# Cells phase of the message passing: arena layout, one-time zeroing of padding rows, and fewer semaphore waits on the tensor engine

A Trainium2 kernel in raw Bass, reviewed for correctness before it was run.

## The reference

~~~python
import numpy as np
import jax
import jax.numpy as jnp
def _softmax(x, axis=-1):
    return jax.nn.softmax(x, axis=axis)
def _gelu(x):
    return jax.nn.gelu(x, approximate=True)
def _silu(x):
    return jax.nn.silu(x)
def _sigmoid(x):
    return jax.nn.sigmoid(x)
def _layernorm(x, axis=-1, eps=1e-05):
    m = jnp.mean(x, axis=axis, keepdims=True)
    v = jnp.var(x, axis=axis, keepdims=True)
    return (x - m) / jnp.sqrt(v + eps)
def _scatter_add(tgt, idx, src, axis=0):
    return tgt.at[idx].add(src)
def _segment_sum(src, seg, n):
    return jax.ops.segment_sum(src, seg, n)
kernel_name = 'mk_gnn_preln_d2_gnn_r16_b816f7'
def setup_inputs(seed: int=0):
    np.random.seed(seed)
    _w = jnp.asarray
    def _rec_inputs():
        import jax
        import jax.numpy as jnp
        _gk = jax.random.key(seed)
        x = -0.000202 + 1 * jax.random.normal(jax.random.fold_in(_gk, 1), (6250, 128), jnp.float32)
        _s = jax.random.randint(jax.random.fold_in(_gk, 2), (100000,), 0, 6250, jnp.int32)
        _d = jax.random.randint(jax.random.fold_in(_gk, 3), (100000,), 0, 6250, jnp.int32)
        _loop = jnp.arange(6250, dtype=jnp.int32)
        src = jnp.concatenate([_s, _d, _loop])
        dst = jnp.concatenate([_d, _s, _loop])
        _o = jnp.argsort(dst, stable=True)
        src = src[_o]
        dst = dst[_o]
        return (x, src, dst)
    x, src, dst = _rec_inputs()
    def _L0_gnn_setup():
        import jax, jax.numpy as jnp
        import numpy as np
        N = 3125
        E = 50000
        D = 128
        L = 2
        EPS = 1e-05
        def _layer_norm(y, g, b):
            mu = jnp.mean(y, axis=-1, keepdims=True)
            var = jnp.mean((y - mu) ** 2, axis=-1, keepdims=True)
            return (y - mu) * jax.lax.rsqrt(var + EPS) * g + b
        key = jax.random.key(seed)
        ks = jax.random.split(key, 16)
        x = jax.random.normal(ks[0], (N, D), dtype=jnp.float32)
        edge_index = jax.random.randint(ks[1], (2, E), 0, N, dtype=jnp.int64)
        s = 1.0 / np.sqrt(D)
        s2 = 1.0 / np.sqrt(2 * D)
        return {'x': x, 'edge_index': edge_index, 'W_enc': jax.random.normal(ks[2], (D, D), jnp.float32) * s, 'b_enc': jnp.zeros((D,), jnp.float32), 'msg_W1': jax.random.normal(ks[3], (L, D, 2 * D), jnp.float32) * s2, 'msg_b1': jnp.zeros((L, D), jnp.float32), 'msg_W2': jax.random.normal(ks[4], (L, D, D), jnp.float32) * s, 'msg_b2': jnp.zeros((L, D), jnp.float32), 'upd_W': jax.random.normal(ks[5], (L, D, 2 * D), jnp.float32) * s2, 'upd_b': jnp.zeros((L, D), jnp.float32), 'ln_g': jnp.ones((L, D), jnp.float32), 'ln_b': jnp.zeros((L, D), jnp.float32), 'W_out': jax.random.normal(ks[6], (D, D), jnp.float32) * s, 'b_out': jnp.zeros((D,), jnp.float32)}
    _L0_gnn_all = _L0_gnn_setup()
    _L0_gnn_in = {k: v for k, v in _L0_gnn_all.items() if k in ('W_enc', 'b_enc', 'msg_W1', 'msg_b1', 'msg_W2', 'msg_b2', 'upd_W', 'upd_b', 'ln_g', 'ln_b', 'W_out', 'b_out')}
    del _L0_gnn_all
    def _L1_gnn_setup():
        import jax, jax.numpy as jnp
        import numpy as np
        NUM_LAYERS = 3
        HIDDEN = 128
        N_NODES = 3125
        N_EDGES = 37500
        key = jax.random.key(seed)
        ks = jax.random.split(key, 5)
        x = jax.random.normal(ks[0], (N_NODES, HIDDEN), dtype=jnp.float32)
        edge_index = jax.random.randint(ks[1], (2, N_EDGES), 0, N_NODES, dtype=jnp.int32)
        scale = 1.0 / np.sqrt(HIDDEN)
        Wl = jax.random.uniform(ks[2], (NUM_LAYERS, HIDDEN, HIDDEN), jnp.float32, -scale, scale)
        bl = jnp.zeros((NUM_LAYERS, HIDDEN), dtype=jnp.float32)
        Wr = jax.random.uniform(ks[3], (NUM_LAYERS, HIDDEN, HIDDEN), jnp.float32, -scale, scale)
        return {'x': x, 'edge_index': edge_index, 'Wl': Wl, 'bl': bl, 'Wr': Wr}
    _L1_gnn_all = _L1_gnn_setup()
    _L1_gnn_in = {k: v for k, v in _L1_gnn_all.items() if k in ('Wl', 'bl', 'Wr')}
    del _L1_gnn_all
    return {'x': x, 'src': src, 'dst': dst, 'L0_gnn_W_enc': _L0_gnn_in['W_enc'], 'L0_gnn_b_enc': _L0_gnn_in['b_enc'], 'L0_gnn_msg_W1': _L0_gnn_in['msg_W1'], 'L0_gnn_msg_b1': _L0_gnn_in['msg_b1'], 'L0_gnn_msg_W2': _L0_gnn_in['msg_W2'], 'L0_gnn_msg_b2': _L0_gnn_in['msg_b2'], 'L0_gnn_upd_W': _L0_gnn_in['upd_W'], 'L0_gnn_upd_b': _L0_gnn_in['upd_b'], 'L0_gnn_ln_g': _L0_gnn_in['ln_g'], 'L0_gnn_ln_b': _L0_gnn_in['ln_b'], 'L0_gnn_W_out': _L0_gnn_in['W_out'], 'L0_gnn_b_out': _L0_gnn_in['b_out'], 'L1_gnn_Wl': _L1_gnn_in['Wl'], 'L1_gnn_bl': _L1_gnn_in['bl'], 'L1_gnn_Wr': _L1_gnn_in['Wr']}
def reference(x, src, dst, L0_gnn_W_enc, L0_gnn_b_enc, L0_gnn_msg_W1, L0_gnn_msg_b1, L0_gnn_msg_W2, L0_gnn_msg_b2, L0_gnn_upd_W, L0_gnn_upd_b, L0_gnn_ln_g, L0_gnn_ln_b, L0_gnn_W_out, L0_gnn_b_out, L1_gnn_Wl, L1_gnn_bl, L1_gnn_Wr):
    import jax
    import jax.numpy as jnp
    def _L0_gnn_ref(x, edge_index, W_enc, b_enc, msg_W1, msg_b1, msg_W2, msg_b2, upd_W, upd_b, ln_g, ln_b, W_out, b_out):
        import jax, jax.numpy as jnp
        import numpy as np
        N = 3125
        E = 50000
        D = 128
        L = 2
        EPS = 1e-05
        def _layer_norm(y, g, b):
            mu = jnp.mean(y, axis=-1, keepdims=True)
            var = jnp.mean((y - mu) ** 2, axis=-1, keepdims=True)
            return (y - mu) * jax.lax.rsqrt(var + EPS) * g + b
        h = x @ W_enc.T + b_enc
        row, col = (edge_index[0], edge_index[1])
        n_layers = msg_W1.shape[0]
        for l in range(n_layers):
            m = jnp.concatenate([h[row], h[col]], axis=-1)
            m = jax.nn.relu(m @ msg_W1[l].T + msg_b1[l])
            m = m @ msg_W2[l].T + msg_b2[l]
            agg = jax.ops.segment_sum(m, col, num_segments=h.shape[0])
            upd = jnp.concatenate([h, agg], axis=-1) @ upd_W[l].T + upd_b[l]
            h = _layer_norm(h + upd, ln_g[l], ln_b[l])
        return h @ W_out.T + b_out
    def _L1_gnn_ref(x, edge_index, Wl, bl, Wr):
        import jax, jax.numpy as jnp
        import numpy as np
        NUM_LAYERS = 3
        HIDDEN = 128
        N_NODES = 3125
        N_EDGES = 37500
        src = edge_index[0]
        dst = edge_index[1]
        n = x.shape[0]
        deg = jax.ops.segment_sum(jnp.ones(src.shape[0], dtype=x.dtype), dst, num_segments=n)
        inv_deg = (1.0 / jnp.maximum(deg, 1.0))[:, None]
        h = x
        for i in range(NUM_LAYERS):
            agg = jax.ops.segment_sum(h[src], dst, num_segments=n) * inv_deg
            h = agg @ Wl[i].T + bl[i] + h @ Wr[i].T
            if i < NUM_LAYERS - 1:
                h = jax.nn.relu(h)
        return h
    edge_index = jnp.stack([src, dst])
    h = jnp.maximum(_layernorm(x, axis=-1), 0.0)
    x = x + _L0_gnn_ref(h, edge_index, L0_gnn_W_enc, L0_gnn_b_enc, L0_gnn_msg_W1, L0_gnn_msg_b1, L0_gnn_msg_W2, L0_gnn_msg_b2, L0_gnn_upd_W, L0_gnn_upd_b, L0_gnn_ln_g, L0_gnn_ln_b, L0_gnn_W_out, L0_gnn_b_out)
    h = jnp.maximum(_layernorm(x, axis=-1), 0.0)
    x = x + _L1_gnn_ref(h, edge_index, L1_gnn_Wl, L1_gnn_bl, L1_gnn_Wr)
    return x
_drawn_inputs = setup_inputs
def setup_inputs(seed=0):
    import zlib
    import numpy as np
    out = dict(_drawn_inputs(seed))
    spreads = {'L0_gnn_b_enc': (0.0, 0.1),
     'L0_gnn_msg_b1': (0.0, 0.1),
     'L0_gnn_msg_b2': (0.0, 0.1),
     'L0_gnn_upd_b': (0.0, 0.8),
     'L0_gnn_ln_g': (1.0, 0.2),
     'L0_gnn_ln_b': (0.0, 0.1),
     'L0_gnn_b_out': (0.0, 0.1),
     'L1_gnn_bl': (0.0, 0.1)}
    factors = {}
    for name, (base, spread) in spreads.items():
        noise = np.random.default_rng([zlib.crc32(name.encode()), seed]).standard_normal(out[name].shape)
        drawn = base * np.exp(spread * noise) if base else spread * noise
        out[name] = jnp.asarray(drawn.astype(out[name].dtype))
    for name, factor in factors.items():
        out[name] = (out[name] * factor).astype(out[name].dtype)
    return out
~~~

## The kernel before

This version passed the check below.

Parts that the change does not touch are left out, as marked.

~~~python
from contextlib import ExitStack
import concourse.bass as bass
from concourse import mybir
F32 = mybir.dt.float32
BF16 = mybir.dt.bfloat16
F16 = mybir.dt.float16
I32 = mybir.dt.int32
U8 = mybir.dt.uint8
F32R = mybir.dt.float32r
ALU = mybir.AluOpType
ACT = mybir.ActivationFunctionType
AX = mybir.AxisListType.X
N = 6250
E = 206250
D = 128
P = 125
NT = N // P
ET = E // P
PAIRS = ET // 2
L0 = 2
L1 = 3
EPS = 1e-5
PARTS = 3
ROW = PARTS * D
CP = 2
CROW = CP * D
TOP = 14
LP = 2
STACKED = 96
W = D + 1
CELL = 128
GROUP = 4
PAIRED = NT // 2
BODY = 2 * NT // GROUP
FIRST = [0, NT // GROUP]
LAST = [(NT - 1) // GROUP, BODY - 1]
RING = 5
MARKED = [4, 4, 4, 4, 4, 5]
BATCH = len(MARKED)
MARKS = 3
BEGIN = [sum(MARKED[:n]) for n in range(BATCH + 1)]
KEPT = 25
KEPT_BUFFERS = 4
CHUNKS = 2 * NT // KEPT
WIDE = 112
SAMPLE = 33
RG = 4
RK = 10
COLS = RG * RK
BOTH = 2 * COLS
SORTS = NT // 2
FORE = RK // 2
IDLE_STATS = 40
WIN = 128 * RK
GW = 32
KS = (NT + 3) // 4
HALVES = [list(range(0, 6)), list(range(6, KS))]
SPARE = KS - 1
SPARE_J = 3
BAND = GW // 2
FULL = NT // 4
VISIT = [len(ks) for ks in HALVES]
SLOT = [0, 1, 2, 0, 1, 2, 3]
SPAN = [3, 4]
CELL_RING = 4
LEAD = 8
PAY = 30
KW = 14
TURNED = KS * RG
TURN_TO = 64
FOLD = NT // 4 * 2
MAGIC = 1.5 * 2.0 ** 23
assert ET % SAMPLE == 0 and BODY % RING == 0 and 4 * FULL + 2 == NT and KS == FULL + 1
assert NT * P == N and ET * P == E and NT % 2 == 0 and ET % 2 == 0
ENC, MSG, UPD_H, UPD_M, OUT, LIN_L, LIN_R = 0, 1, 5, 7, 9, 10, 13
NW = 16
CONSTANTS = 31
B_1, B_UPD, B_OUT, B_LIN = 0, 2, 4, 5
NB = 8
C_B2, C_G, C_B, C_ENC = 0, L0, 2 * L0, 3 * L0
NC = 3 * L0 + 1
LOADS = NW + L0 + NC + NB
PB = 5
TB = 10
NB_LOOPS = NT // TB
assert NB_LOOPS * TB == NT and TB % 2 == 0 and TB % PB == 0
DUOS = NT // 2
PER = TB // 2
TURN, MULT, SPLIT, LOW, TABLE = PER + 1, PER + 2, PER + 3, PER + 4, 2 * PER + 3
# ... lines 90 to 107 left out
def build(nc, x, src, dst, W_enc, b_enc, msg_W1, msg_b1, msg_W2, msg_b2, upd_W, upd_b, ln_g, ln_b,
          W_out, b_out, Wl, bl, Wr, out):
    with ExitStack() as ctx:
        def sb(name, shape, dt=F32):
            return ctx.enter_context(nc.sbuf_tensor(name, shape, dt))
        def sem(name):
            return ctx.enter_context(nc.semaphore(name))
        table_dram = [nc.dram_tensor(f"table_{n}", [N, CROW], F16, kind="Internal").ap() for n in "ab"]
        sums_dram = [nc.dram_tensor(f"sums_{u}", [N + P, W], F32, kind="Internal").ap() for u in range(2)]
        rows_dram = nc.dram_tensor("rows_of_h", [N, LP * D], F16, kind="Internal").ap()
        nodes_dram = nc.dram_tensor("nodes_of_h", [N, D], F32, kind="Internal").ap()
        far_dram = nc.dram_tensor("rows_far", [N, CROW], F16, kind="Internal").ap()
        cells_dram = nc.dram_tensor("cells_kept", [PAIRED, 128, 2 * NT * 126], F16, kind="Internal").ap()
        slots_dram = [nc.dram_tensor(f"slots_turned_{n}", [NT + 2, KS, RG * CELL], dt, kind="Internal").ap() for n, dt in (("from", F16), ("to", U8))]
        regroup_dram = nc.dram_tensor("slots_regrouped", [128, 2, RG, NT * KS], BF16, kind="Internal").ap()
        stack_dram = nc.dram_tensor("rows_stacked", [RG * GW, NT, CROW], F16, kind="Internal").ap()
        Hf = sb("Hf", [128, (NT + 1) * D])
        Hs = Hf[0:P, :].rearrange("p (t d) -> p t d", d=D)
        H = Hs[:, 1:NT + 1, :]
        AGGf = sb("AGGf", [128, (NT + 1) * W])
        AGGs = AGGf[0:P, :].rearrange("p (t d) -> p t d", d=W)
        AGG = AGGs[:, 1:NT + 1, :]
# ... lines 130 to 132 left out
        TAB = tabf[0:P, :].bitcast(BF16).rearrange("p (n t c d) -> p n t c d", n=2, t=NT, c=PARTS)
        TABQ = tabf[:, 0:NT * 2 * D].bitcast(F16).rearrange("p (n t e) -> p n t e", n=2, t=NT)
        TABH = tabf[0:P, 0:NT * 2 * D].bitcast(F16).rearrange("p (n t c d) -> p n t c d", n=2, t=NT, c=CP)
        TABL = tabf[0:P, 0:NT * LP * D // 2].bitcast(F16).rearrange("p (t c d) -> p t c d", t=NT, c=LP)
# ... lines 137 to 139 left out
        GSUM = [tabf[0:P, u * NT * D:(u + 1) * NT * D].rearrange("p (t d) -> p t d", d=D) for u in range(2)]
        HT = Hf.rearrange("p (t d) -> p t d", d=D)[:, 1:NT + 1, 0:P]
        X = tabf[0:P, NT * 2 * D:NT * 3 * D].rearrange("p (t d) -> p t d", d=D)
        XT = tabf[:, NT * 2 * D:NT * 3 * D].rearrange("p (t d) -> p t d", d=D)[:, :, 0:P]
# ... lines 144 to 171 left out
        ident_bf = sb("ident_bf", [128, 128], BF16)
        ident_h = sb("ident_h", [128, 128], F16)
        growth = sb("growth", [128, 3])
        unscale = sb("unscale", [128, L0])
# ... lines 176 to 183 left out
        to_slots = sb("to_slots", [128, RG, NT + 1, KS], BF16)
        row32 = sb("row32", [CP * GW, 1])
        colg = sb("colg", [128, 126], BF16)
        ovidx = sb("ovidx", [128, PAIRED + 1], I32)
        ovto = sb("ovto", [128, NT])
        ovcur = sb("ovcur", [128, 2], I32)
        ovrow = sb("ovrow", [128, LP * D], F16)
        ovone = sb("ovone", [128, 2, 126], F16)
        lo = sb("lo", [1, RG * (NT + 2)])
        loi = sb("loi", [1, RG * (NT + 2)], I32)
        placed = sb("placed", [128, 2])
        missing = sb("missing", [1, 2])
        missingi = sb("missingi", [1, 1], I32)
        arena_words = 11808
        STAGE_WORDS = PB * 2 * D * 4 + 4 * 128
        arena = sb("arena", [128, arena_words])
        kept_words = KEPT * 126 // 2
        KEPT_AT = 4 * 128
        assert KEPT_AT + KEPT_BUFFERS * kept_words <= arena_words and CHUNKS % KEPT_BUFFERS == 0
        def carver(memory, words):
            at = [0]
            def carve(shape, dt=F32):
                n = 1
                for k in shape[1:]:
                    n *= k
                size = (n + 1) // 2 if dt in (BF16, F16) else n
                a = memory[0:shape[0], at[0]:at[0] + size]
                at[0] += size
# ... lines 212 to 242 left out
        earlier = carve([P, 2, P])
        nearl = carve([P, 2])
        wsel = carve([P, 2, 2])
        rows = carve([P, 2, 2, CP, D], F16)
        part = carve([P, 2, 2, D])
        msum = carve([P, 2, W])
        msg = carve([P, 2, W])
        carve = carver(arena, arena_words)
        toN = [carve([P, n * RG * CELL], F16) for n in SPAN]
        toB = [carve([STACKED, n * RG * CELL], F16) for n in SPAN]
        toE = [carve([128, n, RG, GW]) for n in SPAN]
        cur = carve([STACKED, 2, RG, D], F16)
        ovrows = carve([128, CP, D], F16)
        carve = carver(arena[:, STAGE_WORDS:], arena_words - STAGE_WORDS)
        slist = [[None, None], [None, None]]
        for n in range(2):
            slist[0][n] = [carve([128, 4 * RG * CELL], F16), carve([CP * GW, RG * CELL]).bitcast(U8)]
        msgs = carve([128, CELL_RING, RG, W + 1])
        carve = carver(tabf[:, NT * 2 * D:2 * half], 2 * half - NT * 2 * D)
        stack_in = [carve([CP * GW, RG, D], F16) for _ in range(2)]
        for n in range(2):
            slist[1][n] = [carve([128, 4 * RG * CELL], F16), carve([CP * GW, RG * CELL]).bitcast(U8)]
        carve = carver(arena, arena_words)
        oneE = carve([128, MARKS, max(MARKED) * GROUP, 2, 126], BF16)
        cells = carve([128, RING, GROUP, 126], F16)
        curS2 = carve([128, 2 * NT, 2, 2], BF16)
        kept = [arena[:, KEPT_AT + n * kept_words:KEPT_AT + (n + 1) * kept_words].bitcast(F16) for n in range(KEPT_BUFFERS)]
        carve = carver(Hf, NT * D)
        one_cell = carve([128, 2, COLS, NT], BF16)
        payload = carve([128, BOTH, PAY], BF16)
        one_slot1 = carve([128, COLS, CELL], BF16)
        carve = carver(AGGf, NT * W)
        one_slot0 = carve([128, COLS, CELL], BF16)
        ranks_bf = carve([128, 2, RG, RK * NT], BF16)
        prod = carve([128, COLS, NT], BF16)
# ... lines 278 to 331 left out
        psum = ctx.enter_context(nc.psum_tensor("psum", [128, 8, 512], F32))
# ... lines 333 to 521 left out
        def window(eng, at, u, g):
            start = eng.value_load(loi[0:1, at], min_val=0, max_val=E - WIN)
            c = u * COLS + g * RK
            for n, ends in enumerate((src, dst)):
                eng.dma_start(win[:, n, c:c + RK], ends[bass.ds(start, WIN)].rearrange("(p t) -> p t", p=128)).then_inc(o_win, 16)
        def sort_sp(sp, load_weights):
            def windows(at):
# ... lines 529 to 573 left out
        def sort_pe(pe, prepare_weights):
# ... lines 575 to 579 left out
            m.then_inc(o_nless, 1)
            def ranks(n, u, starting=False):
                pe.wait_ge(o_cell, n + 1)
                if not starting:
# ... lines 584 to 603 left out
            def overflow(m):
# ... lines 605 to 612 left out
                o.then_inc(o_ovr, 1)
            def fill(n, u, starting=False):
                pe.wait_ge(o_slot, n + 1)
                if not starting:
# ... lines 617 to 621 left out
                m.then_inc(o_perm, 1)
            def turn(m, starting=False):
                pe.wait_ge(o_S, m * 2 + 2)
                if not starting:
                    pe.wait_ge(o_ST, m)
                for u in range(2):
                    t = pe.transpose(psTurn[0:128, u * CELL // 2:(u + 1) * CELL // 2].bitcast(BF16), Sb[:, u].rearrange("p a k g -> p (a k g)"),
# ... lines 629 to 679 left out
        def sort_act(act, prepare_weights):
            def totals(n, u, starting=False):
                act.wait_ge(o_tot, n + 1)
                if not starting:
                    act.wait_ge(o_rank, n * 2 - 2)
                act.copy(rtot[:, u], psTot[:, 0:RG * NT].rearrange("p (g c) -> p g c", g=RG)).then_inc(o_totc, 1)
            def copy_ranks(n, u, starting=False):
                for h in range(2):
                    act.wait_ge(o_rank, n * 2 + (h + 1))
# ... lines 689 to 691 left out
            def store(m, v, at, tiles, stored):
                act.wait_ge(o_turn, m + 1)
                if stored is not None:
                    act.wait_ge(o_store[v], stored)
                turned = psTurn[:, 0:CELL].bitcast(BF16).rearrange("p (u e) -> p u e", u=2)
                act.copy(STb[:, v], turned[0:TURNED])
                act.copy(STu[TURN_TO:TURN_TO + TURNED, v], turned[TURN_TO:TURN_TO + TURNED])
                act.copy(XT[:, tiles, :], psTurn[:, 256:512].rearrange("k (w p) -> k w p", w=2)[:, :, 0:P]).then_inc(o_ST, 1)
                act.wait_ge(o_ST, m + 1)
                act.dma_start(slots_dram[0][at].rearrange("o k (g e) -> (k g) o e", g=RG), STb[:, v]).then_inc(o_store[v], 16)
                act.dma_start(slots_dram[1][at].rearrange("o k (g e) -> (k g) o e", g=RG), STu[TURN_TO:TURN_TO + TURNED, v]).then_inc(o_store[v], 16)
            view = psSlot[:, 0:RG * PAY].rearrange("p (g e) -> p g e", g=RG)
            def keep_slots(n, u, tile, turned):
                if turned is not None:
                    hold(act, "act", o_turn, turned)
# ... lines 707 to 710 left out
                act.copy(Sb[:, u, :, 0:KS, :], view[:, :, 0:2 * KW].rearrange("p g (a k) -> p a k g", a=2)[:, :, 0:KS, :]).then_inc(o_S, 1)
            def normalise(tile):
                for w in range(2):
                    t = tile(w)
# ... lines 715 to 758 left out
            for u in range(2):
                act.wait_ge(o_store[u], 32 * (SORTS // 2 + 1))
        def sort_dve(dve, input_step):
            step = Steps(dve, o_dve)
# ... lines 763 to 775 left out
            def find_cells(m, v, tiles):
# ... lines 777 to 806 left out
                step.did(dve.scalar_tensor_tensor(out=q1, in0=twice(s_of[:, v]), scalar=1.0, in1=twice(others[:, v]), op0=ALU.add, op1=ALU.mult))
            def mark_cells(n, u, starting=False):
                if u == 0:
                    step.last()
# ... lines 811 to 814 left out
            def pick_ranks(n, u):
# ... lines 816 to 823 left out
                step.after(a)
            def place(m, v, starting=False):
                a = step.did(dve.scalar_tensor_tensor(out=keep, in0=rank, scalar=float(GW), in1=others[:, v], op0=ALU.is_lt, op1=ALU.mult))
                dve.wait_ge(o_kj, m + 1)
# ... lines 828 to 849 left out
            def pick_and_find(m, n, v, w, tiles, starting):
# ... lines 851 to 927 left out
                step.did(dve.tensor_tensor(pairs(payload[:, :, KW:2 * KW]), pairs(one_k), along(to2[:, v], KW), ALU.mult))
            def find_slots(m, starting=False):
                dve.wait_ge(o_ovr, m + 1)
                a = step.did(dve.scalar_tensor_tensor(out=oslot, in0=psOver, scalar=float(SPARE_J * GW + 1), in1=over, op0=ALU.add, op1=ALU.mult))
# ... lines 932 to 1006 left out
        def part_sums(u, p, width):
            return psA[u][0:P, p * D:p * D + width].rearrange("p (o d) -> p o d", o=1)
        def visit_base(kk):
            return LEAD + sum(NT * VISIT[q % 2] for q in range(kk))
        def ahead(kk, lead):
            return {0: 0, 1: kk // 2, 2: 2 * kk, 3: 3 * (kk // 2)}[lead]
        def visit_done(i, kk, pos, lead=0):
            return i * VISIT[kk % 2] + (visit_base(kk) + ahead(kk, lead) + pos + 1)
        def before_visit(i, kk, pos, lead=0):
            n = VISIT[kk % 2]
            at = pos % n
            return visit_done(i, kk, pos - (n - 3 if at < 3 else 3 if at < 6 else n), lead)
        def part_of(at):
            return 0 if at < 3 else 1
        def part_end(kk, half):
            return 2 if half == 0 else VISIT[kk % 2] - 1
        def part_done(kk, tile, half):
            return LEAD + kk // 2 * (4 * NT + 1) + kk % 2 * 2 * NT + 2 * tile + half + 1
        def marks_done(kk, tile, half):
            return LEAD + kk * (2 * NT + 1) + 2 * tile + half + 1
        def positions(kk, half):
            return part_end(kk, half) - 3 * half + 1
        def tiles_before(kk, with_spare):
            return kk * NT + (kk // 2 if with_spare else 0)
        def part_sums(u, p, width):
            return psA[u][0:P, p * D:p * D + width].rearrange("p (o d) -> p o d", o=1)
        def cells_sp(sp, l):
            def lists(kk, w, half, at, free):
                sp.wait_ge(f_toN, free)
                ks = HALVES[kk % 2]
                k0, k1 = ks[3 * half], ks[part_end(kk, half)] + 1
                for a, rows in ((0, 128), (1, CP * GW)):
                    sp.dma_start(slist[w][half][a][0:rows, 0:(k1 - k0) * RG * CELL], slots_dram[a][at, k0:k1, :]
                                 .rearrange("o k e -> o (k e)").to_broadcast([rows, (k1 - k0) * RG * CELL])).then_inc(f_list[w][half], 16)
            def stack(w, at, free):
                sp.wait_ge(f_cur[1], free)
                for c in range(CP):
                    sp.dma_start(stack_in[w][c * GW:(c + 1) * GW], stack_dram[:, at, c * D:(c + 1) * D].rearrange("(g i) o d -> (o i) g d", g=RG)).then_inc(f_stk[w], 16)
            for u in range(2):
                sp.wait_ge(o_store[u], 32 * (SORTS // 2 + 1))
            for w in range(2):
                if w and l == 0:
# ... lines 1049 to 1051 left out
            for c in range(NB_LOOPS):
                sp.wait_ge(m_low, l * DUOS + (c + 1) * PER)
                sp.dma_start(stack_dram[:, c * TB:(c + 1) * TB].rearrange("q t e -> q (t e)"),
                             TABQ[:, 1, c * TB:(c + 1) * TB].rearrange("q t e -> q (t e)")).then_inc(f_stack[c // 2], 16)
                for a, b in ((0, WIDE), (WIDE, P)):
                    sp.dma_start(far_dram.rearrange("(p t) d -> p t d", p=P)[a:b, c * TB:(c + 1) * TB, :].rearrange("p t d -> p (t d)"),
                                 TABH[a:b, 0, c * TB:(c + 1) * TB].rearrange("p t c d -> p (t c d)")).then_inc(f_table, 16)
                if c == 2:
                    sp.wait_ge(f_stack[0], 32 * (l + 1))
                    for w in range(2):
                        stack(w, slice(w, w + 1), 1 + tiles_before(2 * l, False))
            sp.wait_ge(f_stack[1], 32 * (l + 1))
            for h in range(2):
                kk = 2 * l + h
                def ask(i, w):
                    for half in range(2):
                        lists(kk, 1 - w, half, bass.ds(i * 2 + (w + 2), 1), i * 4 + part_done(kk, w - 1, half))
                        if half == 0:
                            stack(1 - w, bass.ds(i * 2 + (w + 1), 1), i * 2 + (1 + tiles_before(kk, False) + w))
                def pair(i):
                    for w in range(2):
                        ask(i, w)
                if h:
                    with sp.Fori(0, NT // 2 - 1) as i:
                        pair(i)
                else:
                    for half in range(2):
                        lists(kk, 0, half, slice(3, 4), part_done(kk, 0, half))
                        if half == 0:
                            stack(0, slice(2, 3), 2 + tiles_before(kk, False))
                    with sp.Fori(1, TB * (NB_LOOPS - 1) // 2 - 1) as i:
                        pair(i)
                    sp.wait_ge(f_stack[2], 16 * (l + 1))
                    with sp.Fori(TB * (NB_LOOPS - 1) // 2 - 1, NT // 2 - 1) as i:
                        pair(i)
                for half in range(2):
                    lists(kk, 1, half, slice(NT, NT + 1), part_done(kk, NT - 3, half))
                    if half == 0:
                        stack(1, slice(NT - 1, NT), 1 + tiles_before(kk, False) + NT - 2)
                if h == 0:
                    for half in range(2):
                        lists(kk + 1, 0, half, slice(1, 2), part_done(kk, NT - 2, half))
                        if half == 0:
                            stack(0, slice(0, 1), 1 + tiles_before(kk, False) + NT - 1)
                else:
                    lists(kk, 0, 0, slice(NT, NT + 1), part_done(kk, NT - 2, 0))
                    stack(0, slice(NT - 1, NT), 1 + tiles_before(kk, False) + NT - 1)
        def linear_factors(pool):
            step = Steps(pool, s_factor)
            squared = reach[:, 0, :]
            def power_of_two(to, at, raised, lifted):
                a = step.did(pool.tensor_scalar(raised, at, 2.0 ** 23, None, ALU.mult))
                hold(pool, "pool", s_factor, a)
                a = step.did(pool.tensor_tensor(lifted, at, raised, ALU.add))
                hold(pool, "pool", s_factor, a)
                a = step.did(pool.tensor_tensor(to, lifted, raised, ALU.subtract))
# ... lines 1108 to 1139 left out
        def cells_pool(pool, l):
            hold(pool, "pool", m_low, (l + 1) * DUOS)
            hold(pool, "pool", m_self, (l + 1) * DUOS)
            pool.memset(msgs[:, :, :, D:W], 1.0).then_inc(f_one, 1)
            linear_factors(pool) if l == 0 else scaled_means(pool)
            if l == 0:
                hold(pool, "pool", o_move, 48 * RG)
            def next_index(t):
                at = slice(t, t + 1) if isinstance(t, int) else bass.ds(t, 1)
                pool.tensor_copy(ovcur[:, 0:1], ovidx[:, at]).then_inc(f_ovi, 1)
            def far_rows(t):
                hold(pool, "pool", f_ovi, t + (l * (PAIRED + 1) + 1))
                pool.indirect_dma_start(ovrows.rearrange("p c d -> p (c d)"), None, far_dram,
                                        bass.IndirectOffsetOnAxis(ap=ovcur[:, 0:1], axis=0)).then_inc(f_over, 16)
            kk = 2 * l + 1
            if l:
# ... lines 1156 to 1158 left out
            with pool.Fori(0, PAIRED) as i:
                hold(pool, "pool", f_gat, i * (2 * VISIT[1]) + visit_done(-1, kk, VISIT[1] - 1, 2))
                far_rows(i)
                pool.wait_ge(f_over, i * 16 + (l * PAIRED + 1) * 16)
                pool.sem_inc(f_far, 2)
                next_index(i + 1)
        def cells_pe(pe, l):
            for h in range(2):
                kk = 2 * l + h
                n, ks = VISIT[h], HALVES[h]
                def gather(i, pos):
                    at, tile = pos % n, pos // n
                    if at in (0, 3):
                        half = part_of(at)
                        pe.wait_ge(f_cur[half], i + (tiles_before(kk, half == 0) + tile + 1 + half))
                        pe.wait_ge(f_toN, i * 2 + part_done(kk, tile, half))
                    pe.wait_ge(f_msg, before_visit(i, kk, pos))
                    if ks[at] == SPARE:
                        pe.wait_ge(f_far, i + (l * NT + tile + 1))
                    b, k = SLOT[at], ks[at]
                    part = part_of(at)
                    for g in range(RG):
                        here = (at - 3 * part) * RG * CELL + g * CELL
                        for p in range(CP):
                            for j in range(RG):
                                q = j * GW
# ... lines 1185 to 1189 left out
                                else:
                                    continue
                                pe.matmul(psCell[b][q:q + GW, g * D:(g + 1) * D], fr, rows, start=g == 0 and p == 0, stop=False,
                                          tile_position=(0, q), skip_group_check=True)
                        for j in range(RG):
                            q = j * GW
                            m = pe.matmul(psCell[b][q:q + GW, g * D:(g + 1) * D], toB[part][:, here + q:here + q + GW], cur[:, part, g, :],
                                          start=g == 0 and 4 * k + j >= NT and j != SPARE_J, stop=True,
                                          tile_position=(0, q), skip_group_check=True)
                    m.then_inc(f_gat, 1)
                def scatter(i, pos):
                    pe.wait_ge(f_msg, visit_done(i, kk, pos))
                    half = part_of(pos)
                    first = pos in (0, 3)
                    if first:
                        pe.wait_ge(f_toE, i * 2 + marks_done(kk, 0, half))
                        pe.wait_ge(f_add[half], i + (kk * (NT + half) + 1 + half))
                    for g in range(RG):
                        q = g * GW
                        m = pe.matmul(psA[half][q:q + GW, 0:W], toE[half][:, pos - 3 * half, g, :], msgs[:, SLOT[pos], g, 0:W], start=first,
                                      stop=pos == part_end(kk, half), tile_position=(0, q), skip_group_check=True)
                    m.then_inc(f_sca, 1)
                pe.wait_ge(f_one, 4 * (l + 1))
                pe.wait_ge(f_msg, visit_base(kk))
                for pos in range(2):
                    gather(0, pos)
                with pe.Fori(0, NT) as i:
                    for pos in range(n):
                        gather(i, pos + 2)
                        scatter(i, pos)
        def cells_act(act, l):
            def own_rows(half, u, loaded, free):
                if loaded is not None:
                    act.wait_ge(f_stk[u], loaded)
                act.wait_ge(f_gat, free)
                act.copy(cur[0:CP * GW, half], stack_in[u]).then_inc(f_cur[half], 1)
            act.wait_ge(m_self, (l + 1) * DUOS)
            act.wait_ge(m_low, (l + 1) * DUOS)
            own_rows(0, 0, 32 * (l * (NT + 1) + 1), visit_base(2 * l) + ahead(2 * l, 2))
            for h in range(2):
                kk = 2 * l + h
                n = VISIT[h]
                act.wait_ge(f_sca, visit_base(kk))
                with act.Fori(0, NT // 2) as i:
                    for w in range(2):
                        for pos in range(n):
                            act.wait_ge(f_gat, i * (2 * n) + visit_done(w, kk, pos, 2))
                            act.wait_ge(f_sca, i * (2 * n) + before_visit(w, kk, pos))
                            act.activation(msgs[:, SLOT[pos], :, 0:D], psCell[SLOT[pos]].rearrange("p (c d) -> p c d", d=D), ACT.Relu
                                           ).then_inc(f_msg, 1)
                            if pos == 0:
                                own_rows(1, w, None, i * (2 * n) + visit_done(w - 1, kk, n - 1, 2))
                            if pos == 3:
                                own_rows(0, 1 - w, i * 32 + 32 * (kk * (NT // 2) + (kk // 2 if w else 0) + 1 + w), i * (2 * n) + visit_done(w, kk, 2, 2))
        def cells_dve(dve, l):
            for h in range(2):
                kk = 2 * l + h
                n = VISIT[h]
                def by_node(i, w, tile, half):
                    v = (w + tile) % 2
                    spare = kk // 2 if (v, half) == (0, 0) else 0
                    dve.wait_ge(f_list[v][half], i * 32 + 32 * (kk * (NT // 2) + spare + (w + tile) // 2 + 1))
                    dve.wait_ge(f_gat, i * (2 * n) + visit_done(w + tile - 1, kk, part_end(kk, half), 2))
                    span = slice(0, positions(kk, half) * RG * CELL)
                    dve.tensor_scalar(toN[half][:, span], slist[v][half][0][0:P, span], row1[0:P, :], None, ALU.is_equal)
                    dve.tensor_scalar(toB[half][0:CP * GW, span], slist[v][half][1][:, span], row32[:], None, ALU.is_equal).then_inc(f_toN, 1)
                def by_slot(i, w, tile, half):
                    count = positions(kk, half)
                    grid = [128, count, RG, GW]
                    at = slice(w + tile, w + tile + 1) if isinstance(i, int) else bass.ds(i * 2 + (w + tile), 1)
                    k0 = HALVES[h][3 * half]
                    dve.wait_ge(f_sca, i * (2 * n) + visit_done(w + tile - 1, kk, part_end(kk, half)))
                    dve.tensor_tensor(toE[half][:, 0:count], col1[:, 0:GW].rearrange("p (o u e) -> p o u e", o=1, u=1).to_broadcast(grid),
                                      to_slots[:, :, at, k0:k0 + count].rearrange("p g o k -> p (o k) g").rearrange("p k (g e) -> p k g e", e=1)
                                      .to_broadcast(grid), ALU.is_equal).then_inc(f_toE, 1)
                def sums(half, at, done, before):
                    hold(dve, "dve", f_sca, done)
                    hold(dve, "dve", f_add[1 - half], before)
                    dve.tensor_tensor(AGGs[:, at, :], AGGs[:, at, :], part_sums(half, 0, W), ALU.add).then_inc(f_add[half], 1)
                if h == 0:
                    dve.wait_ge(m_self, (l + 1) * DUOS)
                    dve.wait_ge(m_low, (l + 1) * DUOS)
                    by_node(0, 0, 0, 0)
                dve.wait_ge(f_toE, LEAD + kk * (2 * NT + 1))
                by_slot(0, 0, 0, 0)
                if h == 0:
                    for unused in (toB[0], cur, toB[1]):
                        dve.memset(unused[CP * GW:STACKED], 0.0).then_inc(f_one, 1)
                with dve.Fori(0, NT // 2) as i:
                    for w in range(2):
                        by_node(i, w, 0, 1)
                        sums(1, bass.ds(i * 2 + w, 1), i * (2 * n) + visit_done(w - 1, kk, n - 1), i * 2 + (kk * NT + w + 1))
                        by_slot(i, w, 0, 1)
                        by_node(i, w, 1, 0)
                        sums(0, bass.ds(i * 2 + (w + 1), 1), i * (2 * n) + visit_done(w, kk, 2), i * 2 + (kk * (NT + 1) + w + 2))
                        by_slot(i, w, 1, 0)
                sums(1, slice(NT, NT + 1), visit_done(NT - 1, kk, n - 1), (kk + 1) * NT + 1)
            dve.wait_ge(f_add[1], 1 + 2 * (l + 1) * (NT + 1))
            dve.wait_ge(f_add[0], 1 + 2 * (l + 1) * NT)
            dve.sem_inc(s_agg, 1)
        def kept_chunk(i, l, c):
            return i * CHUNKS + ((l - 1) * PAIRED * CHUNKS + c)
        def linear_sp(sp, l):
            if l == 0:
                with sp.Fori(0, PAIRED) as i:
                    for pos in range(BODY):
                        sp.wait_ge(l_Cc, group_done(i, 0, pos))
                        sp.dma_start(cells_dram[bass.ds(i, 1), :, pos * GROUP * 126:(pos + 1) * GROUP * 126].rearrange("o p e -> (o p) e"),
                                     cells[:, pos % RING].rearrange("p c e -> p (c e)")).then_inc(l_keep[pos % RING], 16)
                for kept_slot in l_keep:
# ... lines 1300 to 1303 left out
            def loads(i):
                for c in range(CHUNKS):
                    sp.wait_ge(l_chunk, kept_chunk(i, l, c) + 1)
                    sp.dma_start(kept[c % KEPT_BUFFERS], cells_dram[bass.ds(i, 1), :, c * KEPT * 126:(c + 1) * KEPT * 126]
                                 .rearrange("o p e -> (o p) e")).then_inc(l_load[c % KEPT_BUFFERS], 16)
            if l < L1 - 1:
# ... lines 1310 to 1318 left out
        def linear_pool(pool, l):
            def own_slots(tile, u):
                at = u * NT
                for a in range(2):
                    pool.tensor_copy(curS2[:, at:at + 4 * FULL, a, :].rearrange("p (k j) e -> p k j e", j=RG),
                                     regroup[:, a, :, tile, 0:FULL].rearrange("p j o k -> p k j o").to_broadcast([128, FULL, RG, 2]))
                    o = pool.tensor_copy(curS2[:, at + 4 * FULL:at + NT, a, :], regroup[:, a, 0:2, tile, FULL].to_broadcast([128, 2, 2]))
                o.then_inc(l_own, 1)
            def next_index(i):
                at = slice(i, i + 1) if isinstance(i, int) else bass.ds(i, 1)
                pool.tensor_copy(ovcur[:, 0:1], ovidx[:, at]).then_inc(l_ovi, 1)
            def far_rows(i):
# ... lines 1331 to 1355 left out
        def linear_pe(pe, l):
# ... lines 1357 to 1367 left out
            def far_total(i, u):
                pe.wait_ge(l_ovr, i * 16 + 16 * (l * PAIRED + 1))
                pe.wait_ge(l_ovo[u], i + (l * PAIRED + 1))
                pe.matmul(psA[u][0:P, 0:LP * D], ovone[:, u, 0:P], ovrow[:], start=False, stop=False, skip_group_check=True).then_inc(l_ovd[u], 1)
            def total(i, pos):
                pe.wait_ge(l_Cc, group_done(i, 0, pos))
# ... lines 1374 to 1422 left out
        def counts_dve(dve, l):
# ... lines 1424 to 1432 left out
            def far_onehots(i, u):
                hold(dve, "dve", l_ovd[u], i + (l * PAIRED + 1))
                dve.tensor_scalar(ovone[:, u, :], colg[:], ovto[:, bass.ds(i * 2 + u, 1)], None, ALU.is_equal).then_inc(l_ovo[u], 1)
            def finish(i, at, u):
                hold(dve, "dve", l_agg, i * 2 + (l * (NT + 1) + (2 if u == 0 else 1) + 2))
# ... lines 1438 to 1505 left out
        def general_pool(pool, k):
# ... lines 1507 to 1515 left out
            with pool.Fori(0, PAIRS) as i:
                hold(pool, "pool", g_msg, i * 2 + done)
                hold(pool, "pool", g_widx, i * 2 + done)
                for u in range(2):
                    pool.tensor_copy(sidx[:, u:u + 1], srci[:, bass.ds(i * 2 + u, 1)])
                    pool.tensor_copy(didx[:, u:u + 1], dsti[:, bass.ds(i * 2 + u, 1)]).then_inc(g_idx, 1)
                hold(pool, "pool", g_idx, i * 2 + done)
                for u in range(2):
# ... lines 1524 to 1608 left out
        def first_pe(pe):
            pe.wait_ge(o_ST, SORTS)
            pe.wait_ge(s_scaled, 2 * L0)
            pe.wait_ge(s_wM, L0)
# ... lines 1613 to 1723 left out
                reused(dve, m_low, done - 2)
                dve.tensor_tensor(raws[:, q % 3].rearrange("p t n d -> p t (n d)"), psAB[q % 2][0:P, :].rearrange("p (t e) -> p t e", t=2),
                                  abias[:, l:l + 1].rearrange("p o n d -> p o (n d)").to_broadcast([P, 2, 2 * D]), ALU.add).then_inc(m_raw, 1)
                dve.wait_ge(m_raw, done + 1)
                reused(dve, m_self, done - 2)
                dve.tensor_tensor(selfm[:, q % 3], raws[:, q % 3, :, 0, :], raws[:, q % 3, :, 1, :], ALU.add).then_inc(m_sum, 1)
        def first_dve(dve):
            dve.wait_ge(s_pset, CONSTANTS + L0 + 2)
            dve.tensor_copy(AGG[:, :, D], selfs[0:P, 1:NT + 1])
            dve.wait_ge(s_norms, 3)
            summed = psum[:, 2:4, :].rearrange("p b (w d) -> p (b w) d", d=D)
            dve.tensor_reduce(norms[:], summed, AX, ALU.add).then_inc(s_norms, 1)
            dve.tensor_reduce(widest[:], summed[:, 0:L1], AX, ALU.max).then_inc(s_norms, 1)
            for p in range(MULT, DUOS + MULT):
                split_dve(dve, 0, p)
        def between_dve(dve, step, l):
            last = l + 1 == L0
            if l == 0:
                dve.wait_ge(s_agg, 1)
# ... lines 1743 to 2175 left out
_INS = ["x", "src", "dst", "L0_gnn_W_enc", "L0_gnn_b_enc", "L0_gnn_msg_W1", "L0_gnn_msg_b1", "L0_gnn_msg_W2",
        "L0_gnn_msg_b2", "L0_gnn_upd_W", "L0_gnn_upd_b", "L0_gnn_ln_g", "L0_gnn_ln_b", "L0_gnn_W_out",
        "L0_gnn_b_out", "L1_gnn_Wl", "L1_gnn_bl", "L1_gnn_Wr"]
def kernel(**inputs):
# ... lines 2180 to 2184 left out
    for name in _INS:
        a = np.ascontiguousarray(inputs[name])
        arrays[f"in_{name}"] = a
        args.append(nc.dram_tensor(f"in_{name}", a.shape, mybir.dt.from_np(a.dtype), kind="ExternalInput").ap())
    args.append(nc.dram_tensor("out_0", (N, D), F32, kind="ExternalOutput").ap())
# ... lines 2190 to 2192 left out
~~~

## The change

The change takes waits off the tensor engine in the cells phase. The waits for node rows and for drained partial sums move to the vector engine, which already signals the tensor engine through `f_toN` and `f_toE`. Both halves of `cur` are now refilled one tile ahead. `toB` and `cur` move to arena words that the split stage does not use, so their padding rows 64 to 95 are zeroed once in `first_dve` rather than once per layer.

~~~diff
--- before.py
+++ after.py
@@ -194,8 +194,9 @@
         placed = sb("placed", [128, 2])
         missing = sb("missing", [1, 2])
         missingi = sb("missingi", [1, 1], I32)
         arena_words = 11808
+        STAGE_USED = 2 * 2 * 128 + 3 * 2 * D + 3 * 2 * 2 * D + 3 * 2 * D
         STAGE_WORDS = PB * 2 * D * 4 + 4 * 128
         arena = sb("arena", [128, arena_words])
         kept_words = KEPT * 126 // 2
         KEPT_AT = 4 * 128
@@ -248,17 +249,18 @@
         msum = carve([P, 2, W])
         msg = carve([P, 2, W])
         carve = carver(arena, arena_words)
         toN = [carve([P, n * RG * CELL], F16) for n in SPAN]
+        toE = [carve([128, n, RG, GW]) for n in SPAN]
+        carve([128, STAGE_USED - sum(n * RG * CELL // 2 + n * RG * GW for n in SPAN)])
         toB = [carve([STACKED, n * RG * CELL], F16) for n in SPAN]
-        toE = [carve([128, n, RG, GW]) for n in SPAN]
-        cur = carve([STACKED, 2, RG, D], F16)
         ovrows = carve([128, CP, D], F16)
         carve = carver(arena[:, STAGE_WORDS:], arena_words - STAGE_WORDS)
         slist = [[None, None], [None, None]]
         for n in range(2):
             slist[0][n] = [carve([128, 4 * RG * CELL], F16), carve([CP * GW, RG * CELL]).bitcast(U8)]
         msgs = carve([128, CELL_RING, RG, W + 1])
+        cur = carve([STACKED, 2, RG, D], F16)
         carve = carver(tabf[:, NT * 2 * D:2 * half], 2 * half - NT * 2 * D)
         stack_in = [carve([CP * GW, RG, D], F16) for _ in range(2)]
         for n in range(2):
             slist[1][n] = [carve([128, 4 * RG * CELL], F16), carve([CP * GW, RG * CELL]).bitcast(U8)]
@@ -1058,17 +1060,17 @@
                                  TABH[a:b, 0, c * TB:(c + 1) * TB].rearrange("p t c d -> p (t c d)")).then_inc(f_table, 16)
                 if c == 2:
                     sp.wait_ge(f_stack[0], 32 * (l + 1))
                     for w in range(2):
-                        stack(w, slice(w, w + 1), 1 + tiles_before(2 * l, False))
+                        stack(w, slice(w, w + 1), 1 + tiles_before(2 * l, True))
             sp.wait_ge(f_stack[1], 32 * (l + 1))
             for h in range(2):
                 kk = 2 * l + h
                 def ask(i, w):
                     for half in range(2):
                         lists(kk, 1 - w, half, bass.ds(i * 2 + (w + 2), 1), i * 4 + part_done(kk, w - 1, half))
                         if half == 0:
-                            stack(1 - w, bass.ds(i * 2 + (w + 1), 1), i * 2 + (1 + tiles_before(kk, False) + w))
+                            stack(1 - w, bass.ds(i * 2 + (w + 1), 1), i * 2 + (1 + tiles_before(kk, True) + w))
                 def pair(i):
                     for w in range(2):
                         ask(i, w)
                 if h:
@@ -1077,26 +1079,26 @@
                 else:
                     for half in range(2):
                         lists(kk, 0, half, slice(3, 4), part_done(kk, 0, half))
                         if half == 0:
-                            stack(0, slice(2, 3), 2 + tiles_before(kk, False))
+                            stack(0, slice(2, 3), 2 + tiles_before(kk, True))
                     with sp.Fori(1, TB * (NB_LOOPS - 1) // 2 - 1) as i:
                         pair(i)
                     sp.wait_ge(f_stack[2], 16 * (l + 1))
                     with sp.Fori(TB * (NB_LOOPS - 1) // 2 - 1, NT // 2 - 1) as i:
                         pair(i)
                 for half in range(2):
                     lists(kk, 1, half, slice(NT, NT + 1), part_done(kk, NT - 3, half))
                     if half == 0:
-                        stack(1, slice(NT - 1, NT), 1 + tiles_before(kk, False) + NT - 2)
+                        stack(1, slice(NT - 1, NT), 1 + tiles_before(kk, True) + NT - 2)
                 if h == 0:
                     for half in range(2):
                         lists(kk + 1, 0, half, slice(1, 2), part_done(kk, NT - 2, half))
                         if half == 0:
-                            stack(0, slice(0, 1), 1 + tiles_before(kk, False) + NT - 1)
+                            stack(0, slice(0, 1), 1 + tiles_before(kk, True) + NT - 1)
                 else:
                     lists(kk, 0, 0, slice(NT, NT + 1), part_done(kk, NT - 2, 0))
-                    stack(0, slice(NT - 1, NT), 1 + tiles_before(kk, False) + NT - 1)
+                    stack(0, slice(NT - 1, NT), 1 + tiles_before(kk, True) + NT - 1)
         def linear_factors(pool):
             step = Steps(pool, s_factor)
             squared = reach[:, 0, :]
             def power_of_two(to, at, raised, lifted):
@@ -1168,12 +1170,9 @@
                 n, ks = VISIT[h], HALVES[h]
                 def gather(i, pos):
                     at, tile = pos % n, pos // n
                     if at in (0, 3):
-                        half = part_of(at)
-                        pe.wait_ge(f_cur[half], i + (tiles_before(kk, half == 0) + tile + 1 + half))
-                        pe.wait_ge(f_toN, i * 2 + part_done(kk, tile, half))
-                    pe.wait_ge(f_msg, before_visit(i, kk, pos))
+                        pe.wait_ge(f_toN, i * 2 + part_done(kk, tile, part_of(at)))
                     if ks[at] == SPARE:
                         pe.wait_ge(f_far, i + (l * NT + tile + 1))
                     b, k = SLOT[at], ks[at]
                     part = part_of(at)
@@ -1202,15 +1201,14 @@
                     half = part_of(pos)
                     first = pos in (0, 3)
                     if first:
                         pe.wait_ge(f_toE, i * 2 + marks_done(kk, 0, half))
-                        pe.wait_ge(f_add[half], i + (kk * (NT + half) + 1 + half))
                     for g in range(RG):
                         q = g * GW
                         m = pe.matmul(psA[half][q:q + GW, 0:W], toE[half][:, pos - 3 * half, g, :], msgs[:, SLOT[pos], g, 0:W], start=first,
                                       stop=pos == part_end(kk, half), tile_position=(0, q), skip_group_check=True)
                     m.then_inc(f_sca, 1)
-                pe.wait_ge(f_one, 4 * (l + 1))
+                pe.wait_ge(f_one, 4 + l)
                 pe.wait_ge(f_msg, visit_base(kk))
                 for pos in range(2):
                     gather(0, pos)
                 with pe.Fori(0, NT) as i:
@@ -1224,24 +1222,25 @@
                 act.wait_ge(f_gat, free)
                 act.copy(cur[0:CP * GW, half], stack_in[u]).then_inc(f_cur[half], 1)
             act.wait_ge(m_self, (l + 1) * DUOS)
             act.wait_ge(m_low, (l + 1) * DUOS)
-            own_rows(0, 0, 32 * (l * (NT + 1) + 1), visit_base(2 * l) + ahead(2 * l, 2))
+            for half in range(2):
+                own_rows(half, 0, 32 * (l * (NT + 1) + 1), visit_base(2 * l) + ahead(2 * l, 2))
             for h in range(2):
                 kk = 2 * l + h
                 n = VISIT[h]
                 act.wait_ge(f_sca, visit_base(kk))
                 with act.Fori(0, NT // 2) as i:
                     for w in range(2):
                         for pos in range(n):
+                            if pos == 2:
+                                own_rows(0, 1 - w, i * 32 + 32 * (kk * (NT // 2) + (kk // 2 if w else 0) + 1 + w), i * (2 * n) + visit_done(w, kk, 2, 2))
+                            if pos == n - 1:
+                                own_rows(1, 1 - w, None, i * (2 * n) + visit_done(w, kk, n - 1, 2))
                             act.wait_ge(f_gat, i * (2 * n) + visit_done(w, kk, pos, 2))
                             act.wait_ge(f_sca, i * (2 * n) + before_visit(w, kk, pos))
                             act.activation(msgs[:, SLOT[pos], :, 0:D], psCell[SLOT[pos]].rearrange("p (c d) -> p c d", d=D), ACT.Relu
                                            ).then_inc(f_msg, 1)
-                            if pos == 0:
-                                own_rows(1, w, None, i * (2 * n) + visit_done(w - 1, kk, n - 1, 2))
-                            if pos == 3:
-                                own_rows(0, 1 - w, i * 32 + 32 * (kk * (NT // 2) + (kk // 2 if w else 0) + 1 + w), i * (2 * n) + visit_done(w, kk, 2, 2))
         def cells_dve(dve, l):
             for h in range(2):
                 kk = 2 * l + h
                 n = VISIT[h]
@@ -1251,15 +1250,17 @@
                     dve.wait_ge(f_list[v][half], i * 32 + 32 * (kk * (NT // 2) + spare + (w + tile) // 2 + 1))
                     dve.wait_ge(f_gat, i * (2 * n) + visit_done(w + tile - 1, kk, part_end(kk, half), 2))
                     span = slice(0, positions(kk, half) * RG * CELL)
                     dve.tensor_scalar(toN[half][:, span], slist[v][half][0][0:P, span], row1[0:P, :], None, ALU.is_equal)
+                    hold(dve, "dve", f_cur[half], i * 2 + (tiles_before(kk, True) + w + tile + 1 + half))
                     dve.tensor_scalar(toB[half][0:CP * GW, span], slist[v][half][1][:, span], row32[:], None, ALU.is_equal).then_inc(f_toN, 1)
                 def by_slot(i, w, tile, half):
                     count = positions(kk, half)
                     grid = [128, count, RG, GW]
                     at = slice(w + tile, w + tile + 1) if isinstance(i, int) else bass.ds(i * 2 + (w + tile), 1)
                     k0 = HALVES[h][3 * half]
                     dve.wait_ge(f_sca, i * (2 * n) + visit_done(w + tile - 1, kk, part_end(kk, half)))
+                    dve.wait_ge(f_add[half], i * 2 + (kk * (NT + half) + w + tile + 1 + half))
                     dve.tensor_tensor(toE[half][:, 0:count], col1[:, 0:GW].rearrange("p (o u e) -> p o u e", o=1, u=1).to_broadcast(grid),
                                       to_slots[:, :, at, k0:k0 + count].rearrange("p g o k -> p (o k) g").rearrange("p k (g e) -> p k g e", e=1)
                                       .to_broadcast(grid), ALU.is_equal).then_inc(f_toE, 1)
                 def sums(half, at, done, before):
@@ -1271,11 +1272,8 @@
                     dve.wait_ge(m_low, (l + 1) * DUOS)
                     by_node(0, 0, 0, 0)
                 dve.wait_ge(f_toE, LEAD + kk * (2 * NT + 1))
                 by_slot(0, 0, 0, 0)
-                if h == 0:
-                    for unused in (toB[0], cur, toB[1]):
-                        dve.memset(unused[CP * GW:STACKED], 0.0).then_inc(f_one, 1)
                 with dve.Fori(0, NT // 2) as i:
                     for w in range(2):
                         by_node(i, w, 0, 1)
                         sums(1, bass.ds(i * 2 + w, 1), i * (2 * n) + visit_done(w - 1, kk, n - 1), i * 2 + (kk * NT + w + 1))
@@ -1729,8 +1727,13 @@
                 dve.tensor_tensor(selfm[:, q % 3], raws[:, q % 3, :, 0, :], raws[:, q % 3, :, 1, :], ALU.add).then_inc(m_sum, 1)
         def first_dve(dve):
             dve.wait_ge(s_pset, CONSTANTS + L0 + 2)
             dve.tensor_copy(AGG[:, :, D], selfs[0:P, 1:NT + 1])
+            dve.wait_ge(o_ST, SORTS)
+            for u in range(2):
+                dve.wait_ge(o_store[u], 32 * (SORTS // 2 + 1))
+            for unused in (toB[0], toB[1], cur):
+                dve.memset(unused[CP * GW:STACKED], 0.0).then_inc(f_one, 1)
             dve.wait_ge(s_norms, 3)
             summed = psum[:, 2:4, :].rearrange("p b (w d) -> p (b w) d", d=D)
             dve.tensor_reduce(norms[:], summed, AX, ALU.add).then_inc(s_norms, 1)
             dve.tensor_reduce(widest[:], summed[:, 0:L1], AX, ALU.max).then_inc(s_norms, 1)
~~~

## The check

The check is the build for the chip, then a run in the instruction-level simulator with its race detector on. The run must end, and the outputs must be finite and agree with the reference within bounds. The ways it can end:

A. it passes
B. a data race: two accesses to the same memory (SBUF, PSUM or DRAM) that nothing orders, a PSUM bank conflict among them
C. a semaphore race: a wait that different increments can meet, or an increment or clear that is not ordered with a wait and can change what the wait sees
D. deadlock or hang: instructions wait on each other for ever, whether the build finds the cycle, the simulator stops, or the run times out
E. NaN or inf turns up in an output or on the way
F. wrong values: finite, but they differ from the reference by more than the check allows
G. a read of memory that was never written or still holds another tile's data, or an access out of bounds
H. the build refuses the kernel: no space, an operand or instruction that the hardware rules do not allow, or a check of the builder such as low-precision accumulation
I. the chip stops the program with an error

## The review, before the run

The riskiest parts are the moved buffers, then the waits taken off PE, then the new `f_cur` counts.

**Arena.**
- `toN` takes 768+1024 words and `toE` 384+512, ending at 2688. The pad is 3584-2688 = 896.
- `toB` then covers 3584..5376 and `ovrows` 5376..5504, below `STAGE_WORDS` = 5632.
- In the second carve the lists take 3072 and `msgs` 2080. `cur` therefore sits at absolute 10784..11296, within 11808. Nothing visible overlaps it.

**`toE` over the stage.** It now covers 1792..2688, where `toB` lay before. The first write, `by_slot(0, 0, 0, 0)`, follows DVE's waits on `m_self` and `m_low`. The unused mark of tile 50 is followed on DVE by `sums(1, slice(NT, NT + 1), ...)`. The wait on `f_add[1]` before `s_agg` then covers it, because DVE completes in order.

**`f_one`.** Three memsets run once and the pool adds one per layer, giving 4 and then 5. `pe.wait_ge(f_one, 4 + l)` needs all of them.

**`f_cur`.**
- Each half gets 1+2·50 per layer, and `f_cur[1]` carries a lead of 1. `tiles_before(kk, True)` gives 0, 50, 101, 151.
- DVE at kk=1, tile 0, half 1 wants 52, and 1+1+50 have arrived. The unused mark at the end of kk=1 wants 48+53 = 101 on `f_cur[0]`, which is exactly met.
- SP's first stack of layer 1 wants 102, and 1+1+100 have arrived. That count includes the extra read of `stack_in[0]` at tile 49.
- In `ask`, tile T = 2i+w+1 waits for tile T-2's second copy, tb+T, which matches.

**`cur` overwritten in flight.** Half 0 is refilled after the gather at position 2, and half 1 after position n-1, both through `f_gat`. PE reads the new rows only after `f_toN`, whose increment follows DVE's hold on `f_cur`. Half 1 reads `stack_in` after half 0's `f_stk` wait on the same engine.

**`psCell` without the `f_msg` wait in `gather`.** Gather p follows scatter p-3 in PE order, and that scatter waits for `f_msg` of p-3. Reuse needs p-3 with six visits, or p-3, p-4 or p-7 with seven. The first three gathers are covered by `pe.wait_ge(f_msg, visit_base(kk))`.

**`psA` without the `f_add` wait in `scatter`.** `by_slot(t, 1)` wants kk·51+t+2, which the preceding `sums(1, ...)` supplies. `by_slot(t+1, 0)` wants kk·50+t+2, from `sums(0, ...)`. The wait before the loop wants kk·50+1, already there. PE then waits on `f_toE`.

**Deadlock.** The new chain is SP stack → ACT copy → DVE `toB` → PE.
- Stack T needs only the copy ACT made during tile T-3.
- Lists for T need `f_toN` of T-2.
- ACT's early copy at position 2 waits for a gather that needs no message from position 2.
- The copy at n-1 waits for a gather whose preceding scatter is n-4.

No cycle appears. In `first_dve`, the `o_ST` and `o_store` waits depend on sort and weight work that needs nothing more from DVE.

**Uninitialised reads.** Matmuls read 96 rows. Rows 0..63 are written each visit, and rows 64..95 are set over every column.

**Numerics.** Operands and summation order are unchanged.

**Least trusted place.** It is the single early memset. It needs two things from code that is not shown:
- Sort or weight staging must have left words 3584..5376 and 10784..11296 once `o_ST` and `o_store` are met.
- Work between the layers must stay below `STAGE_USED`.

The first would show as a race, the second as wrong values or NaN in layer 1. The four terms of `STAGE_USED` are consistent with the visible shapes of `raws` and `selfm`. SP already writes list buffers in this arena with `o_store` as its main visible gate.

A 0.71, B 0.12, C 0.03, D 0.04, E 0.02, F 0.05, G 0.02, H 0.01, I 0.00

Forecast: A.

## The result

The version passed the check. It also gave the right result on a Trainium2 chip.

## Which parts matter

Each of these was run through the same check:

- the change without its part at lines 1090 to 1175 (from `stack(1, slice(NT - 1, NT), 1 + tiles_before(kk, False) + NT - 2)`) of the kernel before: failed with a data race ("RaceCondition: Single-core race (core 0) / READ(tabf) without proper synchronization with prior op WRITE(tabf) that updates cells_tile_rows_loaded1 to 2384, but this READ only waited on cells_tile_rows_loaded1 >= 2368. The prior op is SDMA packets on HWDGE queue of SP (qSPDynamicHW) engines 0,1,2,3,4,5,6,7,8,9,10,11,12,13,14,15 (#1370 on engine 0). / Prior Instruction I-1094 :  SP DMACopy wait:S[cells_tile_rows_copied1]>=149 out=[dt.float16@tabf_set+26112:[[38400, 32], [128, 4], [1, 128]]] in=[dt.float16@rows_stacked_set+12544:[[12800, 32], [409600, 4], ")
- the change without its part at lines 1206 to 1228 (from `pe.wait_ge(f_add[half], i + (kk * (NT + half) + 1 + half))`) of the kernel before: deadlocked ("DeadlockException: Deadlock detected! / simulate(): machine quiescent with 40 timeline(s) still parked — deadlock: /   core 0 I-12262: parked on SemWait { wait: SyncWait { sync_type: semaphore, id: 215, ant_name: Some("cells_tile_rows_copied1"), wait_mode: sem_ge_reg, wait_value: None, wait_reg: Some("DVE_tmp_12259") }, receive_overhead_ns: 11 }")
- the change without its part at lines 1262 to 1733 (from `dve.tensor_tensor(toE[half][:, 0:count], col1[:, 0:GW].rearrange("p (o`) of the kernel before: failed with a semaphore race ("SemaphoreRace: DVE (I-13009) increments semaphore 216:cells_count_column_set from 5 to 6 and is not ordered after PE (I-6130)'s wait for it >= 5, which can be met by Pool (I-2603) (incremented it to 5) and also by this update: on hardware the wait may pass after either.")

## Why

The full version passed. Three runs, each leaving out one part, show which changes must move together.

**`stack_in` reuse, counted through `f_cur[1]`.** ACT's prologue now copies both halves: `for half in range(2): own_rows(half, 0, ...)`. Each layer therefore adds 101 to `f_cur[1]`, where it used to add 100. The thresholds imply a lead of 1, but the line that supplies it is left out.
- After layer 0 the count is 1+101 = 102. At kk=2 the copy of tile t makes it 103+t.
- SP refills `stack_in[1]` with tile 49 after tile 47 has been copied, which is count 150. The new threshold `1 + tiles_before(kk, True) + NT - 2` gives 1+101+48 = 150.
- The old form gives 149, which is only tile 46's copy.
- The first partial run shows this. SP waits for `S[cells_tile_rows_copied1]>=149` and its source offset 12544 is 49·256, so it loads tile 49. The ACT read had waited for 2368 = 74·32, which is the copy of tile 47 (i=23, w=0).
- In layer 0 both forms agree, so the slip appears only in layer 1.

**The refill one tile ahead.** `by_node` now holds on `f_cur[half]`. For tile 0, half 1, at kk=0 it wants 2, and the lead plus the prologue give 2. The second partial run takes the half-1 prologue copy away, and by count the first trip then hangs:
- DVE waits in `by_node(i, 0, 0, 1)` with `f_cur[1]` at 1.
- The next half-1 copy stands at `pos == n - 1` in ACT's code. Before it, ACT must pass the `f_gat` wait for position 3.
- PE's gather at position 3 waits for `f_toN`, which that same `by_node` would increment.

The message names `cells_tile_rows_copied1` on a DVE register wait, which fits. That run also put back `f_one, 4 * (l + 1)`, which would want 8 in layer 1 where only 5 arrive. By count that point is never reached.

**Zeroed rows and `f_one`.** Three memsets in `first_dve` plus one pool increment per layer give 4, then 5, against `4 + l`. The third partial run restored the memsets of every layer. In layer 1 the pool could meet the wait for 5 before DVE's increment from 5 to 6, and the detector reported a semaphore race. The single memset and the new wait value belong together.

**Zeros surviving to layer 1.** `toB` lies at words 3584 to 5376, above `STAGE_USED` = 3584. `cur` lies at 10784 to 11296. `by_node` writes only `toB[half][0:CP * GW, span]`. Leaving `toB` at 1792 would have put its padding rows under the stage (not run).

**`psCell` without the `f_msg` wait.** In PE order gather p follows scatter p-3, which waits for `f_msg` of p-3. `SLOT` repeats at distance 3 or more. A gather issued three ahead instead of two would lose this (not run).

**`psA` without the `f_add` wait in `scatter`.** `by_slot` now waits for kk·51+t+2 (half 1) or kk·50+t+2 (half 0). The preceding `sums` supplies exactly that count. PE follows through `f_toE`.

**Not settled.**
- The third partial run also dropped the `f_add` wait in `by_slot`, but it reported the semaphore. Whether that wait is needed by itself was not run alone.
- The waits on `o_ST` and `o_store` before the memsets were not tested alone. The sort buffers they guard are in lines left out.
- The first partial run also restored PE's `f_cur` and `f_msg` waits. That those waits are unnecessary rests on the full run.

## On a chip

This version gave the right result on a Trainium2 chip, but that is one observed ordering, and a simulator pass only speaks for the orderings its model holds. The Trainium skill's page "DMA: Bandwidth & Descriptors" says that two DMAs in flight on one semaphore can meet a wait before the earlier one has fully landed; each `stack` puts two DMAs on one `f_stk`, and the full multiple of 32 relies on the next refill of that buffer being held back, here by `f_cur[1]`.

## The review in hindsight

The forecast of A was right. The deciding step was the count of `f_cur`: "In `ask`, tile T = 2i+w+1 waits for tile T-2's second copy, tb+T, which matches", together with the exact supply of 52, 101 and 102. That rule gives 150 for the stack of tile 49 at kk=2, the place where the first partial run raced with 149.

The count "giving 4 and then 5" for `f_one` is the pairing that the third partial run broke. The deadlock chain "SP stack → ACT copy → DVE `toB` → PE" is the one along which the second hung once the prologue copy was missing.

The least-trusted place, the single early memset, depended on lines left out, and the review said so. The passing run closes it for this kernel. No real flaw was found.

## What to carry to other kernels

When a prologue gains one extra signal per layer, recount every wait on that semaphore for the second layer, because the first can agree under both the old and the new formula. When a step that ran every layer becomes a single one, change the wait value with it, and never one without the other: the old value can want more increments than arrive, and with the new value but the step still in every layer, a threshold that can be met by one increment and also by another, with nothing ordering that other one after the first or after the wait, is a semaphore race. When a refill moves a tile ahead, check that the first tile still has its own copy before the loop; without it the consumer can wait for a copy that stands behind the consumer's own output.
